# A change to a kernel

A Trainium2 kernel in Tile for eight cores. Each change is traced through the code before it is run; then its result is given, and at the end why.

## The inputs

From the reference program:

~~~python
kernel_name = 'mk_recurrent_d1_jaxref_r4_57ef6a'
~~~

The reference program's inputs, by name, type and shape, before any split over the cores:

~~~text
L0_attn_x: bfloat16 [4, 1024, 256]
L0_attn_Wq: bfloat16 [256, 1024]
L0_attn_bq: bfloat16 [1024]
L0_attn_Wkv: bfloat16 [256, 256]
L0_attn_bkv: bfloat16 [256]
L0_attn_Wo: bfloat16 [1024, 256]
L0_ffn_router_w: bfloat16 [256, 8]
L0_ffn_router_b: bfloat16 [8]
L0_ffn_w1: bfloat16 [8, 256, 1024]
L0_ffn_b1: bfloat16 [8, 1024]
L0_ffn_w2: bfloat16 [8, 1024, 256]
L0_ffn_b2: bfloat16 [8, 256]
~~~

## The kernel

This version passes the check below.

~~~python
import math
import ml_dtypes
import numpy as np
import concourse.bass as bass
import concourse.tile as tile
from concourse import libnrt, mybir
dt = mybir.dt
AF = mybir.ActivationFunctionType
ALU = mybir.AluOpType
AX = mybir.AxisListType
BF, F16, F32, I32, U32 = dt.bfloat16, dt.float16, dt.float32, dt.int32, dt.uint32
T, D, H, HD, E, FF = 1024, 256, 8, 128, 8, 1024
NB = T // 128
CAP = 512
SCALE = 1.0 / math.sqrt(HD)
NEG = -1.0e30
def input_shard_spec():
    return {"L0_attn_x": (("core_a", "core_b"), None, None)}
def _tables():
    pos = np.arange(T, dtype=np.float32)[:, None]
    inv = np.exp(-math.log(10000.0) * np.arange(0, HD, 2, dtype=np.float32) / HD).astype(np.float32)
    ang = pos * inv[None, :]
    pe = np.zeros((T, HD), np.float32)
    pe[:, 0::2] = np.sin(ang)
    pe[:, 1::2] = np.cos(ang)
    blk = pe.reshape(NB, 64, 2, HD).transpose(0, 2, 1, 3)
    pe_k = np.ascontiguousarray(blk.reshape(T, HD).T).astype(np.float16)
    pe_q = np.stack([np.ascontiguousarray(blk[:, h].reshape(512, HD).T) for h in range(2)]).astype(np.float16)
    r = np.arange(64)
    ktok = (2 * r[None, :] + np.arange(2)[:, None]).reshape(128)
    mask = np.zeros((2, 128, 192), np.float32)
    for h in range(2):
        m = np.where(ktok[None, :] > (2 * r + h)[:, None], NEG, 0.0)
        mask[h, :, 0:128] = np.concatenate([m, m])
        mask[h, :, 128:192] = m.T
    return pe_k, pe_q, mask.astype(ml_dtypes.bfloat16)
def kernel(tc, ins, outs):
    nc = tc.nc
    out = outs[0]
    x = ins["L0_attn_x"]
    pid = nc.partition_id()
    half = pid % 2
    pe_k_np, pe_q_np, mask_np = _tables()
    pe_k_d = nc.inline_tensor(pe_k_np, name="pe_k_table")
    pe_q_d = nc.inline_tensor(pe_q_np, name="pe_q_table")
    mask_d = nc.inline_tensor(mask_np, name="mask_table")
    with (
        tc.sbuf_pool(name="const", bufs=1) as cp,
        tc.sbuf_pool(name="work", bufs=2) as wp,
        tc.tile_pool(name="dr", bufs=1, space=bass.MemoryType.DRAM) as dp,
        tc.psum_pool(name="ps_v", bufs=3) as ps_v,
        tc.psum_pool(name="ps_t", bufs=1) as ps_t,
    ):
        V = nc.vector
        ps_s_cm = tc.psum_pool(name="ps_s", bufs=2)
        ps_s = ps_s_cm.__enter__()
        xk = cp.tile([128, NB, D], BF, name="xk", tag="ba")
        xv = x[0].rearrange("(g j r s) d -> g s r j d", g=2, r=64, s=2)
        for g in (1, 0):
            for s in range(2):
                eng = nc.sync if s == 0 else nc.scalar
                eng.dma_start(out=xk[64 * s:64 * s + 64, 4 * g:4 * g + 4, :], in_=xv[g, s])
        vec = cp.tile([128, 128], BF, name="vec")
        V.memset(vec[:], 0.0)
        wact = cp.tile([128, 1], F32, name="wact")
        V.memset(wact[:], 0.0)
        nc.scalar.activation(wact[:], wact[:], AF.Exp)
        wkv = cp.tile([128, 2, 256], BF, name="wkv")
        nc.sync.dma_start(out=wkv[:], in_=ins["L0_attn_Wkv"][:, :].rearrange("(k p) n -> p k n", p=128))
        wq = cp.tile([128, 2, 1024], BF, name="wq", tag="bb")
        nc.sync.dma_start(out=wq[:], in_=ins["L0_attn_Wq"][:, :].rearrange("(k p) n -> p k n", p=128))
        nc.scalar.dma_start(out=vec[0:8, :], in_=ins["L0_attn_bq"][:].rearrange("(a b) -> a b", b=128))
        nc.scalar.dma_start(out=vec[8:10, :], in_=ins["L0_attn_bkv"][:].rearrange("(a b) -> a b", b=128))
        nc.scalar.dma_start(out=vec[10:74, :], in_=ins["L0_ffn_b1"][:, :].rearrange("e (a b) -> (e a) b", b=128))
        nc.scalar.dma_start(out=vec[74:90, :], in_=ins["L0_ffn_b2"][:, :].rearrange("e (a b) -> (e a) b", b=128))
        peq = cp.tile([128, 512], F16, name="peq")
        nc.sync.dma_start(out=peq[:], in_=pe_q_d[bass.ds(half, 1)].rearrange("s p n -> (s p) n"))
        pek = cp.tile([128, T], F16, name="pek")
        nc.sync.dma_start(out=pek[:], in_=pe_k_d[:, :])
        xo = cp.tile([128, 4, D], BF, name="xo")
        nc.sync.dma_start(out=xo[:], in_=x[0].rearrange("(t p s) d -> s p t d", p=128, s=2)[bass.ds(half, 1)].rearrange("s p t d -> (s p) t d"))
        maskb = cp.tile([128, 192], BF, name="maskb")
        nc.sync.dma_start(out=maskb[:], in_=mask_d[bass.ds(half, 1)].rearrange("s p n -> (s p) n"))
        rw = cp.tile([128, 2, E], BF, name="rw")
        nc.sync.dma_start(out=rw[:], in_=ins["L0_ffn_router_w"][:, :].rearrange("(k p) e -> p k e", p=128))
        bvb = cp.tile([128, HD], BF, name="bvb")
        nc.sync.dma_start(out=bvb[:], in_=ins["L0_attn_bkv"][HD:2 * HD].partition_broadcast(128))
        rb = cp.tile([128, E], BF, name="rb")
        nc.sync.dma_start(out=rb[:], in_=ins["L0_ffn_router_b"][:].partition_broadcast(128))
        wo = cp.tile([128, H, D], BF, name="wo")
        w1 = cp.tile([128, E, 2, FF], BF, name="w1")
        w2 = cp.tile([128, E, 8, D], BF, name="w2")
        nc.sync.dma_start(out=wo[:], in_=ins["L0_attn_Wo"][:, :].rearrange("(h p) n -> p h n", p=128))
        for e in range(E):
            nc.sync.dma_start(out=w1[:, e], in_=ins["L0_ffn_w1"][e].rearrange("(k p) n -> p k n", p=128))
            nc.sync.dma_start(out=w2[:, e], in_=ins["L0_ffn_w2"][e].rearrange("(c p) n -> p c n", p=128))
        warm = cp.tile([128, 512], BF, name="warm")
        V.memset(warm[:], 0.0)
        wps0 = ps_t.tile([128, 512], F32, name="wps0", tag="pt")
        for i in range(26):
            nc.tensor.matmul(wps0[:], lhsT=warm[:, 0:128], rhs=warm[:], start=True, stop=True)
        mhalf = cp.tile([128, 12], F32, name="mhalf")
        nc.gpsimd.memset(mhalf[:], -0.5)
        id16 = cp.tile([128, 128], F16, name="id16")
        nc.gpsimd.memset(id16[:], 1.0)
        nc.gpsimd.affine_select(out=id16[:], in_=id16[:], pattern=[[-1, 128]], compare_op=ALU.is_equal, fill=0.0, base=0, channel_multiplier=1)
        idb = cp.tile([128, 128], BF, name="idb")
        V.tensor_copy(out=idb[:], in_=id16[:])
        mv = cp.tile([128, 12, 2], F32, name="mv")
        rstd = cp.tile([128, 12], F32, name="rstd")
        xn = cp.tile([128, NB, D], F16, name="xn", tag="bc")
        xno = cp.tile([128, 4, D], BF, name="xno")
        def ln_stats(src, base):
            for j in range(4):
                st = wp.tile([128, 6], F32, name="st", bufs=4)
                V.bn_stats(out=st[:], in_=src[:, j, :])
                V.bn_aggr(out=mv[:, base + j, :], in_=st[:])
            ve = wp.tile([128, 4], F32, name="ve")
            V.tensor_scalar(out=ve[:], in0=mv[:, base:base + 4, 1], scalar1=1e-5, scalar2=None, op0=ALU.add)
            nc.gpsimd.tensor_tensor(out=rstd[:, base:base + 4], in0=ve[:], in1=mhalf[:, base:base + 4], op=ALU.pow)
        def ln_apply(src, dst, base):
            for j in range(4):
                V.tensor_scalar(out=dst[:, j, :], in0=src[:, j, :], scalar1=mv[:, base + j, 0:1], scalar2=rstd[:, base + j:base + j + 1], op0=ALU.subtract, op1=ALU.mult)
        for g in (1, 0):
            ln_stats(xk[:, 4 * g:4 * g + 4, :], 4 * g)
        xnT = cp.tile([128, 2, T], F16, name="xnT", tag="bd")
        kT = cp.tile([128, T], F16, name="kT")
        v = cp.tile([128, NB, HD + 1], BF, name="v")
        nc.gpsimd.memset(v[:, :, HD:HD + 1], 1.0)
        vps = ps_v.tile([128, 128], BF, name="vps", tag="pv")
        nc.tensor.transpose(vps[:], vec[:], idb[:])
        vt = cp.tile([128, 128], F32, name="vt")
        ones = cp.tile([128, 128], BF, name="ones")
        nc.gpsimd.memset(ones[:], 1.0)
        maskT = cp.tile([128, H, 64], BF, name="maskT")
        nc.gpsimd.tensor_copy(out=maskT[:], in_=maskb[:, 128:192].unsqueeze(1).to_broadcast([128, H, 64]))
        q16 = cp.tile([128, NB, H, 64], F16, name="q16")
        h64 = half * 64
        def kproj(g):
            kp = ps_v.tile([128, 512], F32, name="kp", tag="pv")
            for k in range(2):
                nc.tensor.matmul(kp[:], lhsT=wkv[:, k, 0:128], rhs=xnT[:, k, 512 * g:512 * g + 512], start=(k == 0), stop=(k == 1))
            V.scalar_tensor_tensor(out=kT[:, 512 * g:512 * g + 512], in0=kp[:], scalar=vt[:, 8:9], in1=pek[:, 512 * g:512 * g + 512], op0=ALU.add, op1=ALU.add)
        def qproj(g, mode):
            for h2 in range(4):
                if mode == "pe":
                    qp = ps_s.tile([128, 2, 512], F32, name="qp", tag="sp")
                else:
                    qp = ps_v.tile([128, 2, 256], F32, name="qp", tag="pv")
                for a in range(2):
                    hd = 2 * h2 + a
                    act = mode == "pe" and a == 1
                    qv = qp[:, a, 0:256].rearrange("p (m c) -> p m c", c=64)
                    for k in range(2):
                        nc.tensor.matmul(qv, lhsT=wq[:, k, 128 * hd:128 * hd + 128], rhs=xnT[:, k, 512 * g:512 * g + 512].rearrange("p (m c) -> p m c", c=128)[:, :, bass.ds(h64, 64)], start=(k == 0), stop=(k == 1 and not act))
                    if act:
                        nc.tensor.matmul(qp[:, a, 0:256], lhsT=id16[:], rhs=peq[:, 256 * g:256 * g + 256], start=False, stop=True)
                        nc.scalar.activation(q16[:, 4 * g:4 * g + 4, hd, :], qv, AF.Identity, bias=vt[:, hd:hd + 1])
                    else:
                        V.scalar_tensor_tensor(out=q16[:, 4 * g:4 * g + 4, hd, :], in0=qv, scalar=vt[:, hd:hd + 1], in1=peq[:, 256 * g:256 * g + 256].rearrange("p (m c) -> p m c", c=64), op0=ALU.add, op1=ALU.add)
        def vproj(g):
            vp = ps_v.tile([128, 4, 128], F32, name="vp", tag="pv")
            for j in range(4):
                for k in range(2):
                    nc.tensor.matmul(vp[:, j, :], lhsT=xnT[:, k, 512 * g + 128 * j:512 * g + 128 * j + 128], rhs=wkv[:, k, 128:256], start=(k == 0), stop=(k == 1))
            V.tensor_tensor(out=v[:, 4 * g:4 * g + 4, 0:HD], in0=vp[:], in1=bvb[:].unsqueeze(1).to_broadcast([128, 4, HD]), op=ALU.add)
        for g in (1, 0):
            ln_apply(xk[:, 4 * g:4 * g + 4, :], xn[:, 4 * g:4 * g + 4, :], 4 * g)
            tp = ps_v.tile([128, 2, 512], F16, name="tp", tag="pv")
            for j in range(4):
                for k in range(2):
                    nc.tensor.transpose(tp[:, k, 128 * j:128 * j + 128], xn[:, 4 * g + j, 128 * k:128 * k + 128], id16[:])
            if g == 1:
                V.tensor_copy(out=vt[:], in_=vps[:])
            for k in range(2):
                eng = V.tensor_copy if k == 0 else nc.scalar.copy
                eng(xnT[:, k, 512 * g:512 * g + 512], tp[:, k, :])
            if g == 1:
                qproj(1, "pe")
        kproj(0)
        kproj(1)
        aT = cp.tile([128, 4, H, 128], BF, name="aT")
        s_sb = cp.tile([128, 4, D], BF, name="s_sb")
        rcall = cp.tile([128, 7, 4], F32, name="rcall")
        negc = cp.tile([128, 1], F32, name="negc")
        steps = []
        for m in range(NB - 1, 0, -1):
            js = list(range(m + 1))
            for i in range(0, m + 1, 2):
                steps.append((m, js[i:i + 2]))
        sidx = {m: [i for i, st_ in enumerate(steps) if st_[0] == m] for m in range(1, NB)}
        pts, pvs = {}, {}
        def scores(i):
            m, js = steps[i]
            sp = ps_s.tile([128, 2, 512], F32, name="sp")
            qv = q16[:, m, :, :].rearrange("p a c -> p (a c)")
            for a, j in enumerate(js):
                nc.tensor.matmul(sp[:, a, :], lhsT=kT[:, 128 * j:128 * j + 128], rhs=qv, start=True, stop=(j != m))
                if j == m:
                    nc.tensor.matmul(sp[:, a, :], lhsT=idb[:], rhs=maskT[:].rearrange("p a c -> p (a c)"), start=False, stop=True)
            if i == 0:
                cm = cp.tile([128, 1], BF, name="cm")
                V.tensor_reduce(out=cm[:], in_=sp[:, 0, :], op=ALU.max, axis=AX.X)
                cps = ps_t.tile([128, 1], F32, name="cps", tag="pt")
                nc.tensor.matmul(cps[:], lhsT=ones[:], rhs=cm[:], start=True, stop=True)
                V.tensor_scalar(out=negc[:], in0=cps[:], scalar1=-1.06 * SCALE / 128.0, scalar2=None, op0=ALU.mult)
            if js[0] == 0:
                pts[m] = wp.tile([128, NB, 512], BF, name="pt", tag="hh")
            n = len(js)
            nc.scalar.activation(pts[m][:, js[0]:js[0] + n, :], sp[:, 0:n, :], AF.Exp, bias=negc[:, 0:1], scale=SCALE)
        def values(m, u):
            p = u // 2
            if u % 2 == 0:
                pvs[m, p] = ps_v.tile([128, 2, HD + 1], F32, name=f"pv{p}", tag="pv")
            pv = pvs[m, p]
            for j in range(m + 1):
                nc.tensor.matmul(pv[:, u % 2, :], lhsT=pts[m][:, j, 128 * u:128 * u + 128], rhs=v[:, j, :], start=(j == 0), stop=(j == m))
            if u % 2 == 1:
                rc = rcall[:, m - 1, 2 * p:2 * p + 2]
                V.reciprocal(out=rc, in_=pv[:, :, HD])
                an = wp.tile([128, 2, HD], BF, name=f"an{p}", bufs=2)
                V.tensor_tensor(out=an[:], in0=pv[:, :, 0:HD], in1=rc.unsqueeze(2).to_broadcast([128, 2, HD]), op=ALU.mult)
                ans.setdefault(m, []).append(an)
        ans = {}
        def flush(m):
            tp = ps_t.tile([128, 4, 128], BF, name="atp", tag="pt")
            for u in range(4):
                nc.tensor.transpose(tp[:, u, :], ans[m][u // 2][:, u % 2, :], idb[:])
            t, q = m // 2, m % 2
            V.tensor_copy(out=aT[:, t, :, 64 * q:64 * q + 64], in_=tp[:].rearrange("p u (h c) -> p (u h) c", h=2))
        def exact_unit(m, hp, pT):
            n = 128 * (m + 1)
            sp = ps_s.tile([128, T], F32, name="spx", tag="sp")
            lhsT = q16[:, m, 2 * hp:2 * hp + 2, :].rearrange("p a c -> p (a c)")
            for c0 in range(0, n, 512):
                w = min(512, n - c0)
                nc.tensor.matmul(sp[:, c0:c0 + w], lhsT=lhsT, rhs=kT[:, c0:c0 + w], start=True, stop=(c0 + w != n))
            nc.tensor.matmul(sp[:, n - 128:n], lhsT=idb[:], rhs=maskb[:, 0:128], start=False, stop=True)
            nm = wp.tile([128, 1], F32, name="nm", bufs=4)
            V.tensor_reduce(out=nm[:], in_=sp[:, 0:n], op=ALU.max, axis=AX.X, negate=True)
            V.tensor_scalar(out=nm[:], in0=nm[:], scalar1=SCALE, scalar2=None, op0=ALU.mult)
            w = 1024 if m else 128
            pr = wp.tile([128, w], F16, name=f"pr{w}", tag="a1" if m else "pr", bufs=1 if m else 4)
            sm = wp.tile([128, 1], F32, name="sm", bufs=4)
            nc.scalar.activation(pr[:, 0:n], sp[:, 0:n], AF.Exp, bias=nm[:, 0:1], scale=SCALE, accum_out=sm[:])
            rc = wp.tile([128, 1], F32, name="rc", bufs=4)
            V.reciprocal(out=rc[:], in_=sm[:])
            V.tensor_scalar(out=pr[:, 0:n], in0=pr[:, 0:n], scalar1=rc[:, 0:1], scalar2=None, op0=ALU.mult)
            return pr
        def exact_t(m, hp, pr, pT):
            tp = ps_t.tile([128, NB, 128], F16, name="ptp", tag="pt")
            for j in range(m + 1):
                nc.tensor.transpose(tp[:, j, :], pr[:, 128 * j:128 * j + 128], id16[:])
            V.tensor_copy(out=pT[:, 0:m + 1, 128 * hp:128 * hp + 128], in_=tp[:, 0:m + 1, :])
        def exact_v(m, pT):
            ap_ = ps_v.tile([128, H, 64], F32, name="ap_", tag="pv")
            for j in range(m + 1):
                nc.tensor.matmul(ap_[:].rearrange("p h c -> p (h c)"), lhsT=v[:, j, 0:HD], rhs=pT[:, j, :], start=(j == 0), stop=(j == m))
            t, q = m // 2, m % 2
            V.tensor_copy(out=aT[:, t, :, 64 * q:64 * q + 64], in_=ap_[:])
        FB = {}
        def first_block(stage):
            if stage == 0:
                sp = ps_v.tile([128, 4, 128], F32, name="sp0", tag="pv")
                for u in range(4):
                    nc.tensor.matmul(sp[:, u, :], lhsT=q16[:, 0, 2 * u:2 * u + 2, :].rearrange("p a c -> p (a c)"), rhs=kT[:, 0:128], start=True, stop=False)
                    nc.tensor.matmul(sp[:, u, :], lhsT=idb[:], rhs=maskb[:, 0:128], start=False, stop=True)
                nm = cp.tile([128, 4], F32, name="nm0")
                V.tensor_reduce(out=nm[:], in_=sp[:], op=ALU.max, axis=AX.X, negate=True)
                V.tensor_scalar(out=nm[:], in0=nm[:], scalar1=SCALE, scalar2=None, op0=ALU.mult)
                pr = FB["pr"] = cp.tile([128, 4, 128], F16, name="pr0")
                sm = FB["sm"] = cp.tile([128, 4], F32, name="sm0")
                for u in range(4):
                    nc.scalar.activation(pr[:, u, :], sp[:, u, :], AF.Exp, bias=nm[:, u:u + 1], scale=SCALE, accum_out=sm[:, u:u + 1])
            elif stage == 1:
                pr, sm = FB["pr"], FB["sm"]
                rc = cp.tile([128, 4], F32, name="rc0")
                V.reciprocal(out=rc[:], in_=sm[:])
                V.tensor_tensor(out=pr[:], in0=pr[:], in1=rc[:].unsqueeze(2).to_broadcast([128, 4, 128]), op=ALU.mult)
            elif stage == 2:
                tp = ps_v.tile([128, 4, 128], F16, name="ptp0", tag="pv")
                for u in range(4):
                    nc.tensor.transpose(tp[:, u, :], FB["pr"][:, u, :], id16[:])
                V.tensor_copy(out=pT0[:, 0, :], in_=tp[:].rearrange("p u c -> p (u c)"))
            else:
                exact_v(0, pT0)
        def attn_exact(m):
            pT = cp.tile([128, NB, 512], F16, name="pT", tag="cs")
            for hp in range(4):
                exact_t(m, hp, exact_unit(m, hp, pT), pT)
            exact_v(m, pT)
        S4 = [128, 4, E]
        R = {}
        def router_a():
            R["tri"] = tri = cp.tile([128, 128], BF, name="tri")
            nc.gpsimd.affine_select(out=tri[:], in_=ones[:], pattern=[[1, 128]], compare_op=ALU.is_gt, fill=0.0, base=0, channel_multiplier=-1)
            R["io8"] = io8 = cp.tile([128, E], F32, name="io8")
            nc.gpsimd.iota(io8[:], pattern=[[1, E]], base=0, channel_multiplier=0, allow_small_or_imprecise_dtypes=True)
            R["iot"] = iot = cp.tile([128, T], F16, name="iot")
            nc.gpsimd.iota(iot[:], pattern=[[1, T]], base=0, channel_multiplier=0, allow_small_or_imprecise_dtypes=True)
            ln_stats(xo[:], 8)
            op_ = ps_v.tile([128, 2, 512], BF, name="op_", tag="pv")
            for t in range(4):
                for k in range(2):
                    nc.tensor.transpose(op_[:, k, 128 * t:128 * t + 128], xo[:, t, 128 * k:128 * k + 128], idb[:])
            xoT = cp.tile([128, 2, 512], BF, name="xoT", tag="fin")
            V.tensor_copy(out=xoT[:], in_=op_[:])
            rp = ps_v.tile([128, 5, E], F32, name="rp", tag="pv")
            for k in range(2):
                nc.tensor.matmul(rp[:, 4, :], lhsT=ones[:], rhs=rw[:, k, :], start=(k == 0), stop=(k == 1))
            for t in range(4):
                for k in range(2):
                    nc.tensor.matmul(rp[:, t, :], lhsT=xoT[:, k, 128 * t:128 * t + 128], rhs=rw[:, k, :], start=(k == 0), stop=(k == 1))
            rs_ = cp.tile([128, 5, E], F32, name="rs_")
            V.tensor_copy(out=rs_[:], in_=rp[:])
            lg = cp.tile(S4, F32, name="lg")
            tmp = cp.tile(S4, F32, name="tmp")
            V.tensor_tensor(out=tmp[:], in0=rs_[:, 4:5, :].to_broadcast(S4), in1=mv[:, 8:12, 0:1].to_broadcast(S4), op=ALU.mult)
            V.tensor_tensor(out=lg[:], in0=rs_[:, 0:4, :], in1=tmp[:], op=ALU.subtract)
            V.tensor_tensor(out=lg[:], in0=lg[:], in1=rstd[:, 8:12].unsqueeze(2).to_broadcast(S4), op=ALU.mult)
            V.tensor_tensor(out=lg[:], in0=lg[:], in1=rb[:].unsqueeze(1).to_broadcast(S4), op=ALU.add)
            R["mx"] = mx = cp.tile([128, 4, 8], F32, name="mx")
            ix = cp.tile([128, 4, 8], U32, name="ix")
            for t in range(4):
                V.max(out=mx[:, t, :], in_=lg[:, t, :])
                V.max_index(out=ix[:, t, :], in_max=mx[:, t, :], in_values=lg[:, t, :])
            ixf = cp.tile([128, 4, 2], F32, name="ixf")
            V.tensor_copy(out=ixf[:], in_=ix[:, :, 0:2])
            R["oh"] = oh = [cp.tile(S4, F32, name=f"oh{i}") for i in range(2)]
            for i in range(2):
                V.tensor_tensor(out=oh[i][:], in0=io8[:].unsqueeze(1).to_broadcast(S4), in1=ixf[:, :, i:i + 1].to_broadcast(S4), op=ALU.is_equal)
            R["keep"] = keep = cp.tile(S4, BF, name="keep")
            V.tensor_tensor(out=keep[:], in0=oh[0][:], in1=oh[1][:], op=ALU.add)
            ln_apply(xo[:], xno[:], 8)
        def router_b():
            keep, oh, tri = R["keep"], R["oh"], R["tri"]
            cpz = ps_v.tile([128, 5, E], F32, name="cpz", tag="pv")
            for t in range(4):
                for u in range(t):
                    nc.tensor.matmul(cpz[:, t, :], lhsT=ones[:], rhs=keep[:, u, :], start=(u == 0), stop=False)
                nc.tensor.matmul(cpz[:, t, :], lhsT=tri[:], rhs=keep[:, t, :], start=(t == 0), stop=True)
            for t in range(4):
                nc.tensor.matmul(cpz[:, 4, :], lhsT=ones[:], rhs=keep[:, t, :], start=(t == 0), stop=(t == 3))
            sc = [cp.tile([128, 16], F32, name=f"sc{i}") for i in range(4)]
            for i in range(4):
                nc.gpsimd.memset(sc[i][:], 0.0)
            V.tensor_copy(out=sc[0][:, 8:16], in_=cpz[:, 4, :])
            for i in range(3):
                V.tensor_tensor(out=sc[i + 1][:, 8:16], in0=sc[i][:, 8:16], in1=sc[i][:, 8 - (1 << i):16 - (1 << i)], op=ALU.add)
            R["ni"] = ni = cp.tile([128, 16], I32, name="ni")
            base = sc[3][:, 7:15]
            pos = cp.tile(S4, F32, name="pos")
            V.tensor_tensor(out=pos[:], in0=cpz[:, 0:4, :], in1=base.unsqueeze(1).to_broadcast(S4), op=ALU.add)
            R["pf"], R["si"] = [], []
            for i in range(2):
                V.tensor_tensor(out=oh[i][:], in0=oh[i][:], in1=pos[:], op=ALU.mult)
                pf = cp.tile([128, 4], F32, name=f"pf{i}")
                V.tensor_reduce(out=pf[:], in_=oh[i][:], op=ALU.add, axis=AX.X)
                si = cp.tile([128, 4], U32, name=f"si{i}")
                V.tensor_copy(out=si[:], in_=pf[:])
                R["pf"].append(pf)
                R["si"].append(si)
            sent = []
            for t in range(4):
                for i in range(2):
                    d = nc.gpsimd.indirect_dma_start(out=xdr[:, :], out_offset=bass.IndirectOffsetOnAxis(ap=R["si"][i][:, t:t + 1], axis=0), in_=xno[:, t, :], in_offset=None)
                    for p in sent:
                        tc.declare_no_dep(d.ins, p.ins, reason="the slots of all scatters are distinct rows")
                    sent.append(d)
            for i in range(2):
                nc.gpsimd.memset(yTe[i][:], 0.0)
            nc.gpsimd.memset(xsT[:, :, T:], 0.0)
            V.tensor_scalar(out=ni[:, 0:8], in0=sc[0][:, 8:16], scalar1=1.0, scalar2=None, op0=ALU.max)
            V.tensor_copy(out=ni[:, 8:16], in_=base)
            R["xg"] = xg = cp.tile([128, 8, D], BF, name="xg", tag="ba")
            rd = nc.sync.dma_start(out=xg[:], in_=xdr[:, :].rearrange("(c p) d -> p c d", p=128))
            for p in sent:
                tc.add_manual_dep(rd.ins, p.ins.name, mybir.DependencyInfo(mybir.DependencyClass.Sync, mybir.DependencyReason.DATA), reason="reads the rows of every scatter")
            mx = R["mx"]
            gd = cp.tile([128, 4], F32, name="gd")
            V.tensor_tensor(out=gd[:], in0=mx[:, :, 1], in1=mx[:, :, 0], op=ALU.subtract)
            ge = cp.tile([128, 4], F32, name="ge")
            nc.scalar.activation(ge[:], gd[:], AF.Exp)
            R["g"] = g = [cp.tile([128, 4], F32, name=f"g{i}") for i in range(2)]
            V.tensor_scalar(out=g[0][:], in0=ge[:], scalar1=1.0, scalar2=None, op0=ALU.add)
            V.reciprocal(out=g[0][:], in_=g[0][:])
            V.tensor_tensor(out=g[1][:], in0=g[0][:], in1=ge[:], op=ALU.mult)
        ct = cp.tile([128, 4, T], F16, name="ct", tag="ct")
        CS = {}
        def gate_rows(t):
            a1 = wp.tile([128, T], F16, name="a1", bufs=1)
            V.tensor_scalar(out=ct[:, t, :], in0=R["iot"][:], scalar1=R["pf"][0][:, t:t + 1], scalar2=R["g"][0][:, t:t + 1], op0=ALU.is_equal, op1=ALU.mult)
            V.tensor_scalar(out=a1[:], in0=R["iot"][:], scalar1=R["pf"][1][:, t:t + 1], scalar2=R["g"][1][:, t:t + 1], op0=ALU.is_equal, op1=ALU.mult)
            V.tensor_tensor(out=ct[:, t, :], in0=ct[:, t, :], in1=a1[:], op=ALU.add)
        def gate_cols(i):
            if i == 0:
                CS["cs"] = cp.tile([128, 8, 4, 128], F16, name="cs", tag="cs")
            cs = CS["cs"]
            tp = ps_v.tile([128, 2, 4, 128], F16, name="ctp", tag="pv")
            for a in range(2):
                for t in range(4):
                    nc.tensor.transpose(tp[:, a, t, :], ct[:, t, 256 * i + 128 * a:256 * i + 128 * a + 128], id16[:])
            V.tensor_copy(out=cs[:, 2 * i:2 * i + 2], in_=tp[:])
        xsT = cp.tile([128, 2, T + CAP], BF, name="xsT")
        yT = cp.tile([128, 2, T + CAP], BF, name="yT")
        def dispatch(i):
            tp = ps_v.tile([128, 2, 512], BF, name="xtp", tag="pv")
            for k in range(2):
                for c in range(4):
                    nc.tensor.transpose(tp[:, k, 128 * c:128 * c + 128], R["xg"][:, 4 * i + c, 128 * k:128 * k + 128], idb[:])
            for k in range(2):
                eng = V.tensor_copy if k == 0 else nc.scalar.copy
                eng(xsT[:, k, 512 * i:512 * i + 512], tp[:, k, :])
        engs = {"pe": nc.tensor, "act": nc.scalar, "dve": nc.vector}
        ET = {"pe": mybir.EngineType.PE, "act": mybir.EngineType.Activation, "dve": mybir.EngineType.DVE}
        regs, bases = {}, {}
        def load_counts():
            why = "counts are clamped to at least 1 and at most 512 tokens route to one expert"
            _, cv = nc.values_load_multi_w_load_instructions(R["ni"][0:1, 0:8], engines=list(ET.values()), min_val=1, max_val=CAP, skip_runtime_bounds_check_because=why)
            _, bv = nc.values_load_multi_w_load_instructions(R["ni"][0:1, 8:16], engines=list(ET.values()) + [mybir.EngineType.Pool], min_val=0, max_val=T, skip_runtime_bounds_check_because="prefix sums of the counts, which add up to 1024")
            for nm, eng in engs.items():
                for e0 in (0, 4):
                    rr_ = [eng.shape_register(e0 + i) for i in range(4)]
                    eng.move_shape(rr_, [[(1, cv[e0 + i])] for i in range(4)])
                    for i in range(4):
                        regs[nm, e0 + i] = rr_[i]
            for e in range(E):
                bases[e] = bv[e]
        def dyn(ap, nm, e):
            return ap.shape_from_register(regs[nm, e])
        hhs, xss, P = {}, {}, {}
        yTe = [cp.tile([128, 2, CAP], BF, name=f"yTe{i}") for i in range(2)]
        def up(e, c2):
            if c2 == 0:
                hhs[e] = wp.tile([128, 8, CAP], BF, name="hh", tag="hh")
                xss[e] = wp.tile([128, 2, CAP], BF, name="xs", bufs=3)
                eng = nc.gpsimd if e > 1 else V
                eng.tensor_copy(out=xss[e][:], in_=xsT[:, :, bass.ds(bases[e], CAP)])
            hh = hhs[e]
            for a in range(2):
                c = 2 * c2 + a
                hp = P["h"].tile([128, CAP], F32, name="hp", tag="hp")
                for k in range(2):
                    nc.tensor.matmul(dyn(hp[:], "pe", e), lhsT=w1[:, e, k, 128 * c:128 * c + 128], rhs=dyn(xss[e][:, k, :], "pe", e), start=(k == 0), stop=(k == 1))
                b = vt[:, 10 + 8 * e + c:11 + 8 * e + c]
                if a == 0:
                    nc.scalar.activation(dyn(hh[:, c, :], "act", e), dyn(hp[:], "act", e), AF.Relu, bias=b)
                else:
                    V.tensor_scalar(out=dyn(hh[:, c, :], "dve", e), in0=dyn(hp[:], "dve", e), scalar1=b, scalar2=0.0, op0=ALU.add, op1=ALU.max)
        yps = {}
        def down(e, k, hf):
            if hf == 0:
                yps[e, k] = ps_v.tile([128, CAP], F32, name="yp", tag="pv")
            yp = yps[e, k]
            for c in range(4 * hf, 4 * hf + 4):
                nc.tensor.matmul(dyn(yp[:], "pe", e), lhsT=w2[:, e, c, 128 * k:128 * k + 128], rhs=dyn(hhs[e][:, c, :], "pe", e), start=(c == 0), stop=(c == 7))
            if hf == 1:
                b = vt[:, 74 + 2 * e + k:75 + 2 * e + k]
                if k == 0:
                    nc.scalar.activation(dyn(yTe[e % 2][:, k, :], "act", e), dyn(yp[:], "act", e), AF.Identity, bias=b)
                else:
                    V.tensor_scalar(out=dyn(yTe[e % 2][:, k, :], "dve", e), in0=dyn(yp[:], "dve", e), scalar1=b, scalar2=None, op0=ALU.add)
                    V.tensor_copy(out=yT[:, :, bass.ds(bases[e], CAP)], in_=yTe[e % 2][:])
        xdr = dp.tile([T, D], BF, name="xdr")
        for i in sidx[7]:
            scores(i)
            if i == 1:
                vproj(0)
                router_a()
            if i == 2:
                qproj(0, "dve")
                vproj(1)
        pT0 = cp.tile([128, 1, 512], F16, name="pT0")
        for m in range(NB - 1, 0, -1):
            nxt = list(sidx[m - 1]) if m > 1 else []
            for u in range(4):
                if nxt and (u == 0 or len(nxt) >= 4 - u):
                    scores(nxt.pop(0))
                values(m, u)
                if u == 1 and m + 1 in ans:
                    flush(m + 1)
                if m == 7 and u == 0:
                    router_b()
                if m == 6 and u < 2:
                    first_block(u)
                if m == 5 and u < 2:
                    first_block(2 + u)
                if m == 3:
                    gate_rows(u)
            for i in nxt:
                scores(i)
        flush(1)
        rr = cp.tile([128, 2], F32, name="rr")
        rcv = rcall[:].rearrange("p m u -> p (m u)")
        V.tensor_reduce(out=rr[:, 0:1], in_=rcv, op=ALU.min, axis=AX.X)
        V.tensor_reduce(out=rr[:, 1:2], in_=rcv, op=ALU.max, axis=AX.X)
        okt = cp.tile([128, 2], F32, name="okt")
        V.tensor_scalar(out=okt[:, 0:1], in0=rr[:, 0:1], scalar1=1e-35, scalar2=None, op0=ALU.is_ge)
        V.tensor_scalar(out=okt[:, 1:2], in0=rr[:, 1:2], scalar1=1e25, scalar2=None, op0=ALU.is_le)
        okb = cp.tile([128, 1], BF, name="okb")
        V.tensor_tensor(out=okb[:], in0=okt[:, 0:1], in1=okt[:, 1:2], op=ALU.mult)
        okp = ps_t.tile([128, 1], F32, name="okp", tag="pt")
        nc.tensor.matmul(okp[:], lhsT=ones[:], rhs=okb[:], start=True, stop=True)
        bad = cp.tile([128, 1], I32, name="bad")
        V.tensor_scalar(out=bad[:], in0=okp[:], scalar1=127.5, scalar2=None, op0=ALU.is_lt)
        def proj(t):
            wps = ps_v.tile([128, D], F32, name="wps", tag="pv")
            for hd in range(H):
                nc.tensor.matmul(wps[:], lhsT=aT[:, t, hd, :], rhs=wo[:, hd, :], start=(hd == 0), stop=(hd == H - 1))
            nc.scalar.mul(s_sb[:, t, :], wps[:], 0.5)
        flag = nc.values_load(bad[0:1, 0:1], min_val=0, max_val=1)
        with tc.If(flag > 0, preferred_fallthrough_block=False):
            for m in range(NB - 1, 0, -1):
                attn_exact(m)
        ps_s_cm.__exit__(None, None, None)
        ps_h_cm = tc.psum_pool(name="ps_h", bufs=4)
        P["h"] = ps_h_cm.__enter__()
        load_counts()
        dispatch(0)
        dispatch(1)
        recv = [cp.tile([128, 8, D], BF, name=f"recv{t}", tag="b"+"abcd"[t]) for t in range(4)]
        for r in recv:
            nc.gpsimd.memset(r[:], 0.0)
        for c2 in range(4):
            up(0, c2)
        for e in range(E):
            for c2 in range(4):
                if e + 1 < E:
                    up(e + 1, c2)
                down(e, c2 // 2, c2 % 2)
            if e < 4:
                proj(3 - e)
            else:
                gate_cols(e - 4)
        yr = cp.tile([128, 8, D], BF, name="yr")
        for i in range(4):
            tp = ps_v.tile([128, 2, D], BF, name="ytp", tag="pv")
            for a in range(2):
                for k in range(2):
                    nc.tensor.transpose(tp[:, a, 128 * k:128 * k + 128], yT[:, k, 256 * i + 128 * a:256 * i + 128 * a + 128], idb[:])
            if i % 2 == 0:
                V.tensor_copy(out=yr[:, 2 * i:2 * i + 2, :], in_=tp[:])
            else:
                nc.scalar.copy(yr[:, 2 * i:2 * i + 2, :], tp[:])
        fin = cp.tile([128, 4, D], BF, name="fin", tag="fin")
        ov = out[:, :, :].rearrange("b (t p s) d -> t p b (s d)", t=4, s=2)
        for t in (3, 2, 1, 0):
            o2 = P["h"].tile([128, D], F32, name="o2", tag="hp")
            o = o2[:]
            for c in range(8):
                nc.tensor.matmul(o, lhsT=CS["cs"][:, c, t, :], rhs=yr[:, c, :], start=(c == 0), stop=(c == 7))
            th = wp.tile([128, D], F32, name="th")
            nc.scalar.activation(th[:], o, AF.Tanh, scale=0.5)
            u = wp.tile([128, D], F32, name="u")
            V.scalar_tensor_tensor(out=u[:], in0=th[:], scalar=1.0, in1=o, op0=ALU.add, op1=ALU.mult)
            V.tensor_tensor(out=u[:], in0=u[:], in1=s_sb[:, t, :], op=ALU.mult)
            V.tensor_tensor(out=fin[:, t, :], in0=u[:], in1=xo[:, t, :], op=ALU.add)
        with tc.collective(replica_groups=[list(range(8))], shared_outs=[r[:] for r in recv], sems=4) as cc:
            for arm in tc.SwitchCoreId([mybir.EngineType.Pool], n=256):
                rank = arm.logical % 8
                phys = [libnrt.logical_to_physical_core_id(arm.logical - rank + r, arm.node_id_4, trn_type="TRN2") for r in range(8)]
                masks = [libnrt.get_dma_mask_from_physical(p, phys[0]) for p in phys]
                root = libnrt.PhysicalAddress.from_phys(phys[0])
                for t in (3, 2, 1, 0):
                    cc.remote_dma(recv[t][:, rank, :], fin[:, t, :], remote_sem=cc.sems[t], pid=root.pnc, routing_id=root.rid, dma_engine_mask=masks[rank])
                if rank == 0:
                    for t in (3, 2, 1, 0):
                        cc.wait_inc(cc.sems[t], sum(m.bit_count() for m in masks), acquire=[recv[t][:]])
        for t in (3, 2, 1, 0):
            nc.sync.dma_start(out=ov[t], in_=recv[t][:].rearrange("p (b s) d -> p b (s d)", s=2))
        ps_h_cm.__exit__(None, None, None)
~~~

## The check

Each version is built for the chip and then run in the instruction-level simulator with its race detector on. The run must end, and the outputs must be finite and agree with the reference within bounds. A version can fail by a data race, a semaphore race, a deadlock, NaN or inf, wrong values, a read of memory that it has not written, or a refusal by the build. The simulator fills memory that was never written with NaN and refuses most reads of bytes that still belong to an earlier tile. Tile gives a tile its slot at its first write; tiles of one tag take their slots in the order in which the code first writes them, while other ready work may be reordered; a deadlock over slots is found when the kernel is built.

## Change 1, to the kernel above

~~~diff
--- before.py
+++ after.py
@@ -32,7 +32,7 @@
     for h in range(2):
         m = np.where(ktok[None, :] > (2 * r + h)[:, None], NEG, 0.0)
         mask[h, :, 0:128] = np.concatenate([m, m])
-        mask[h, :, 128:192] = m.T
+        mask[h, :, 128:192] = np.where(m.T < 0, 0.0, 1.0)
     return pe_k, pe_q, mask.astype(ml_dtypes.bfloat16)
 def kernel(tc, ins, outs):
     nc = tc.nc
@@ -118,9 +118,9 @@
             ve = wp.tile([128, 4], F32, name="ve")
             V.tensor_scalar(out=ve[:], in0=mv[:, base:base + 4, 1], scalar1=1e-5, scalar2=None, op0=ALU.add)
             nc.gpsimd.tensor_tensor(out=rstd[:, base:base + 4], in0=ve[:], in1=mhalf[:, base:base + 4], op=ALU.pow)
-        def ln_apply(src, dst, base):
+        def ln_apply(src, dst, base, eng=V):
             for j in range(4):
-                V.tensor_scalar(out=dst[:, j, :], in0=src[:, j, :], scalar1=mv[:, base + j, 0:1], scalar2=rstd[:, base + j:base + j + 1], op0=ALU.subtract, op1=ALU.mult)
+                eng.tensor_scalar(out=dst[:, j, :], in0=src[:, j, :], scalar1=mv[:, base + j, 0:1], scalar2=rstd[:, base + j:base + j + 1], op0=ALU.subtract, op1=ALU.mult)
         for g in (1, 0):
             ln_stats(xk[:, 4 * g:4 * g + 4, :], 4 * g)
         xnT = cp.tile([128, 2, T], F16, name="xnT", tag="bd")
@@ -179,7 +179,7 @@
                 qproj(1, "pe")
         kproj(0)
         kproj(1)
-        aT = cp.tile([128, 4, H, 128], BF, name="aT")
+        aT = cp.tile([128, H, NB, 64], BF, name="aT")
         s_sb = cp.tile([128, 4, D], BF, name="s_sb")
         rcall = cp.tile([128, 7, 4], F32, name="rcall")
         negc = cp.tile([128, 1], F32, name="negc")
@@ -195,9 +195,7 @@
             sp = ps_s.tile([128, 2, 512], F32, name="sp")
             qv = q16[:, m, :, :].rearrange("p a c -> p (a c)")
             for a, j in enumerate(js):
-                nc.tensor.matmul(sp[:, a, :], lhsT=kT[:, 128 * j:128 * j + 128], rhs=qv, start=True, stop=(j != m))
-                if j == m:
-                    nc.tensor.matmul(sp[:, a, :], lhsT=idb[:], rhs=maskT[:].rearrange("p a c -> p (a c)"), start=False, stop=True)
+                nc.tensor.matmul(sp[:, a, :], lhsT=kT[:, 128 * j:128 * j + 128], rhs=qv, start=True, stop=True)
             if i == 0:
                 cm = cp.tile([128, 1], BF, name="cm")
                 V.tensor_reduce(out=cm[:], in_=sp[:, 0, :], op=ALU.max, axis=AX.X)
@@ -208,6 +206,8 @@
                 pts[m] = wp.tile([128, NB, 512], BF, name="pt", tag="hh")
             n = len(js)
             nc.scalar.activation(pts[m][:, js[0]:js[0] + n, :], sp[:, 0:n, :], AF.Exp, bias=negc[:, 0:1], scale=SCALE)
+            if js[-1] == m:
+                nc.gpsimd.tensor_tensor(out=pts[m][:, m, :], in0=pts[m][:, m, :], in1=maskT[:].rearrange("p a c -> p (a c)"), op=ALU.mult)
         def values(m, u):
             p = u // 2
             if u % 2 == 0:
@@ -226,38 +226,11 @@
             tp = ps_t.tile([128, 4, 128], BF, name="atp", tag="pt")
             for u in range(4):
                 nc.tensor.transpose(tp[:, u, :], ans[m][u // 2][:, u % 2, :], idb[:])
-            t, q = m // 2, m % 2
-            V.tensor_copy(out=aT[:, t, :, 64 * q:64 * q + 64], in_=tp[:].rearrange("p u (h c) -> p (u h) c", h=2))
-        def exact_unit(m, hp, pT):
-            n = 128 * (m + 1)
-            sp = ps_s.tile([128, T], F32, name="spx", tag="sp")
-            lhsT = q16[:, m, 2 * hp:2 * hp + 2, :].rearrange("p a c -> p (a c)")
-            for c0 in range(0, n, 512):
-                w = min(512, n - c0)
-                nc.tensor.matmul(sp[:, c0:c0 + w], lhsT=lhsT, rhs=kT[:, c0:c0 + w], start=True, stop=(c0 + w != n))
-            nc.tensor.matmul(sp[:, n - 128:n], lhsT=idb[:], rhs=maskb[:, 0:128], start=False, stop=True)
-            nm = wp.tile([128, 1], F32, name="nm", bufs=4)
-            V.tensor_reduce(out=nm[:], in_=sp[:, 0:n], op=ALU.max, axis=AX.X, negate=True)
-            V.tensor_scalar(out=nm[:], in0=nm[:], scalar1=SCALE, scalar2=None, op0=ALU.mult)
-            w = 1024 if m else 128
-            pr = wp.tile([128, w], F16, name=f"pr{w}", tag="a1" if m else "pr", bufs=1 if m else 4)
-            sm = wp.tile([128, 1], F32, name="sm", bufs=4)
-            nc.scalar.activation(pr[:, 0:n], sp[:, 0:n], AF.Exp, bias=nm[:, 0:1], scale=SCALE, accum_out=sm[:])
-            rc = wp.tile([128, 1], F32, name="rc", bufs=4)
-            V.reciprocal(out=rc[:], in_=sm[:])
-            V.tensor_scalar(out=pr[:, 0:n], in0=pr[:, 0:n], scalar1=rc[:, 0:1], scalar2=None, op0=ALU.mult)
-            return pr
-        def exact_t(m, hp, pr, pT):
-            tp = ps_t.tile([128, NB, 128], F16, name="ptp", tag="pt")
-            for j in range(m + 1):
-                nc.tensor.transpose(tp[:, j, :], pr[:, 128 * j:128 * j + 128], id16[:])
-            V.tensor_copy(out=pT[:, 0:m + 1, 128 * hp:128 * hp + 128], in_=tp[:, 0:m + 1, :])
-        def exact_v(m, pT):
+            V.tensor_copy(out=aT[:, :, m, :], in_=tp[:].rearrange("p u (h c) -> p (u h) c", h=2))
+        def exact_v0(pT):
             ap_ = ps_v.tile([128, H, 64], F32, name="ap_", tag="pv")
-            for j in range(m + 1):
-                nc.tensor.matmul(ap_[:].rearrange("p h c -> p (h c)"), lhsT=v[:, j, 0:HD], rhs=pT[:, j, :], start=(j == 0), stop=(j == m))
-            t, q = m // 2, m % 2
-            V.tensor_copy(out=aT[:, t, :, 64 * q:64 * q + 64], in_=ap_[:])
+            nc.tensor.matmul(ap_[:].rearrange("p h c -> p (h c)"), lhsT=v[:, 0, 0:HD], rhs=pT[:, 0, :], start=True, stop=True)
+            V.tensor_copy(out=aT[:, :, 0, :], in_=ap_[:])
         FB = {}
         def first_block(stage):
             if stage == 0:
@@ -283,12 +256,44 @@
                     nc.tensor.transpose(tp[:, u, :], FB["pr"][:, u, :], id16[:])
                 V.tensor_copy(out=pT0[:, 0, :], in_=tp[:].rearrange("p u c -> p (u c)"))
             else:
-                exact_v(0, pT0)
-        def attn_exact(m):
+                exact_v0(pT0)
+        def attn_exact_all():
             pT = cp.tile([128, NB, 512], F16, name="pT", tag="cs")
-            for hp in range(4):
-                exact_t(m, hp, exact_unit(m, hp, pT), pT)
-            exact_v(m, pT)
+            slide = cp.tile([128, 15, 128], BF, name="slide", tag="bd")
+            nc.gpsimd.memset(slide[:, 0:7, :], 0.0)
+            nc.gpsimd.tensor_copy(out=slide[:, 7, :], in_=maskb[:, 0:128])
+            nc.gpsimd.memset(slide[:, 8:15, :], NEG)
+            sv = slide[:].rearrange("p b c -> p (b c)")
+            with tc.For_i(1, NB) as m:
+                for hp in range(4):
+                    sps = []
+                    mx2 = wp.tile([128, 2], F32, name="mx2")
+                    for a in range(2):
+                        sp = P["h"].tile([128, 512], F32, name="spx", tag="hp")
+                        lhsT = q16[:, bass.ds(m, 1), 2 * hp:2 * hp + 2, :].rearrange("p m a c -> p (m a c)")
+                        nc.tensor.matmul(sp[:], lhsT=lhsT, rhs=kT[:, 512 * a:512 * a + 512], start=True, stop=False)
+                        nc.tensor.matmul(sp[:], lhsT=idb[:], rhs=sv[:, bass.ds((7 - m) * 128 + 512 * a, 512)], start=False, stop=True)
+                        V.tensor_reduce(out=mx2[:, a:a + 1], in_=sp[:], op=ALU.max, axis=AX.X)
+                        sps.append(sp)
+                    nm = wp.tile([128, 1], F32, name="nm")
+                    V.tensor_reduce(out=nm[:], in_=mx2[:], op=ALU.max, axis=AX.X, negate=True)
+                    V.tensor_scalar(out=nm[:], in0=nm[:], scalar1=SCALE, scalar2=None, op0=ALU.mult)
+                    pr = wp.tile([128, T], F16, name="pr", tag="a1", bufs=1)
+                    sm = wp.tile([128, 2], F32, name="sm")
+                    for a in range(2):
+                        nc.scalar.activation(pr[:, 512 * a:512 * a + 512], sps[a][:], AF.Exp, bias=nm[:, 0:1], scale=SCALE, accum_out=sm[:, a:a + 1])
+                    rc = wp.tile([128, 1], F32, name="rc")
+                    V.tensor_reduce(out=rc[:], in_=sm[:], op=ALU.add, axis=AX.X)
+                    V.reciprocal(out=rc[:], in_=rc[:])
+                    V.tensor_scalar(out=pr[:], in0=pr[:], scalar1=rc[:, 0:1], scalar2=None, op0=ALU.mult)
+                    tp = ps_t.tile([128, NB, 128], F16, name="ptp", tag="pt")
+                    for j in range(NB):
+                        nc.tensor.transpose(tp[:, j, :], pr[:, 128 * j:128 * j + 128], id16[:])
+                    V.tensor_copy(out=pT[:, :, 128 * hp:128 * hp + 128], in_=tp[:])
+                ap_ = ps_v.tile([128, 512], F32, name="apx", tag="pv")
+                for j in range(NB):
+                    nc.tensor.matmul(ap_[:], lhsT=v[:, j, 0:HD], rhs=pT[:, j, :], start=(j == 0), stop=(j == NB - 1))
+                V.tensor_copy(out=aT[:, :, bass.ds(m, 1), :].rearrange("p h m c -> p h (m c)"), in_=ap_[:].rearrange("p (h c) -> p h c", c=64))
         S4 = [128, 4, E]
         R = {}
         def router_a():
@@ -304,7 +309,7 @@
                 for k in range(2):
                     nc.tensor.transpose(op_[:, k, 128 * t:128 * t + 128], xo[:, t, 128 * k:128 * k + 128], idb[:])
             xoT = cp.tile([128, 2, 512], BF, name="xoT", tag="fin")
-            V.tensor_copy(out=xoT[:], in_=op_[:])
+            nc.scalar.copy(xoT[:], op_[:])
             rp = ps_v.tile([128, 5, E], F32, name="rp", tag="pv")
             for k in range(2):
                 nc.tensor.matmul(rp[:, 4, :], lhsT=ones[:], rhs=rw[:, k, :], start=(k == 0), stop=(k == 1))
@@ -331,7 +336,7 @@
                 V.tensor_tensor(out=oh[i][:], in0=io8[:].unsqueeze(1).to_broadcast(S4), in1=ixf[:, :, i:i + 1].to_broadcast(S4), op=ALU.is_equal)
             R["keep"] = keep = cp.tile(S4, BF, name="keep")
             V.tensor_tensor(out=keep[:], in0=oh[0][:], in1=oh[1][:], op=ALU.add)
-            ln_apply(xo[:], xno[:], 8)
+            ln_apply(xo[:], xno[:], 8, nc.gpsimd)
         def router_b():
             keep, oh, tri = R["keep"], R["oh"], R["tri"]
             cpz = ps_v.tile([128, 5, E], F32, name="cpz", tag="pv")
@@ -386,6 +391,7 @@
             V.reciprocal(out=g[0][:], in_=g[0][:])
             V.tensor_tensor(out=g[1][:], in0=g[0][:], in1=ge[:], op=ALU.mult)
         ct = cp.tile([128, 4, T], F16, name="ct", tag="ct")
+        CS = {}
         CS = {}
         def gate_rows(t):
             a1 = wp.tile([128, T], F16, name="a1", bufs=1)
@@ -489,6 +495,7 @@
                     gate_rows(u)
             for i in nxt:
                 scores(i)
+        load_counts()
         flush(1)
         rr = cp.tile([128, 2], F32, name="rr")
         rcv = rcall[:].rearrange("p m u -> p (m u)")
@@ -506,21 +513,13 @@
         def proj(t):
             wps = ps_v.tile([128, D], F32, name="wps", tag="pv")
             for hd in range(H):
-                nc.tensor.matmul(wps[:], lhsT=aT[:, t, hd, :], rhs=wo[:, hd, :], start=(hd == 0), stop=(hd == H - 1))
+                nc.tensor.matmul(wps[:], lhsT=aT[:, hd, 2 * t:2 * t + 2, :].rearrange("p m c -> p (m c)"), rhs=wo[:, hd, :], start=(hd == 0), stop=(hd == H - 1))
             nc.scalar.mul(s_sb[:, t, :], wps[:], 0.5)
-        flag = nc.values_load(bad[0:1, 0:1], min_val=0, max_val=1)
-        with tc.If(flag > 0, preferred_fallthrough_block=False):
-            for m in range(NB - 1, 0, -1):
-                attn_exact(m)
         ps_s_cm.__exit__(None, None, None)
         ps_h_cm = tc.psum_pool(name="ps_h", bufs=4)
         P["h"] = ps_h_cm.__enter__()
-        load_counts()
         dispatch(0)
         dispatch(1)
-        recv = [cp.tile([128, 8, D], BF, name=f"recv{t}", tag="b"+"abcd"[t]) for t in range(4)]
-        for r in recv:
-            nc.gpsimd.memset(r[:], 0.0)
         for c2 in range(4):
             up(0, c2)
         for e in range(E):
@@ -528,10 +527,18 @@
                 if e + 1 < E:
                     up(e + 1, c2)
                 down(e, c2 // 2, c2 % 2)
-            if e < 4:
-                proj(3 - e)
-            else:
+            if e == 1:
+                flag = nc.values_load(bad[0:1, 0:1], min_val=0, max_val=1)
+                with tc.If(flag > 0, preferred_fallthrough_block=False):
+                    attn_exact_all()
+            if 2 <= e < 6:
+                proj(5 - e)
+            if e >= 4:
                 gate_cols(e - 4)
+            if e == 6:
+                recv = [cp.tile([128, 8, D], BF, name=f"recv{t}", tag="b"+"abcd"[t]) for t in range(4)]
+                for r in recv:
+                    nc.gpsimd.memset(r[:], 0.0)
         yr = cp.tile([128, 8, D], BF, name="yr")
         for i in range(4):
             tp = ps_v.tile([128, 2, D], BF, name="ytp", tag="pv")
~~~

### Trace

1. Hunks in order.
- `_tables`: mask columns 128:192 become 0/1 instead of NEG/0.
- `ln_apply` gains `eng=V`; `router_a` passes `nc.gpsimd`.
- `aT` becomes `[128, H, NB, 64]`; its writers and `proj` are re-indexed.
- `scores`: the mask matmul is dropped and a GpSimd multiply on `pts[m][:, m, :]` is added.
- `exact_unit`, `exact_t`, `exact_v` are removed; `exact_v0` and `attn_exact_all` appear, with `slide` (tag "bd"), `pT` (tag "cs"), `spx` (tag "hp"), `pr` (tag "a1") and a `For_i`.
- `xoT` copy moves to ScalarE. A second `CS = {}` appears.
- `load_counts()` moves before `flush(1)`; the `If` moves to the end of e == 1; `proj` runs at e = 2..5; `recv` and its memsets move to e == 6.

2. Mask table. `m` is 64 queries by 128 keys, so `m.T` is `[128, 64]`, and `np.where(m.T < 0, 0.0, 1.0)` gives 1 where allowed. Who reads columns 128:192? Only `maskT`, copied from `maskb[:, 128:192]`. `first_block` and `slide` read `maskb[:, 0:128]`, still additive. No reader mixes the two forms.

3. Scores. Is every accumulation group still closed? The single matmul has `start=True, stop=True`, so each bank half is complete. m = 7: steps are [0,1],[2,3],[4,5],[6,7]; the last has `js[-1] == 7` and multiplies block 7. m = 6: the last step is [6] and multiplies block 6. m = 1: [0,1] multiplies block 1. Exactly one multiply per m, after the Exp that wrote it in the code.

4. The multiply's operands: `pts[m]` and `maskT` are SBUF, both bf16 `[128, 512]`; GpSimd touches no PSUM. `values` reads `pts[m]` later, and Tile tracks the write, so PE waits for Pool. The multiply is in place on the same partitions.

5. Could exponentials of masked entries overflow, making inf times 0? `negc` subtracts 1.06 times a mean of row maxima taken at i == 0 from key block 0, which was never masked for m = 7. Future keys in the diagonal block have scores of the same kind as the permitted nearby keys, including the diagonal key with its full positional product. bf16 has fp32's exponent range, and the accepted denominators reach about 1e35. With these inputs an overflow confined to masked keys is not suggested by the code. After the multiply, masked weights are exactly 0, as before.

6. `ln_apply` on GpSimd. `src` is `xo`, `dst` is `xno`, scalars `mv` and `rstd` are SBUF `[128, 1]`. All are SBUF, one partition to itself, with no cross-core reading. `xno` is then read by the scatters, issued from the same engine; the data dependency through `xno` carries the wait. The default `eng=V` binds after `V = nc.vector`.

7. `nc.scalar.copy(xoT[:], op_[:])` reads a 2 KiB bf16 PSUM tile into SBUF; ScalarE may read any dtype from PSUM. The closing line is that `rp` reads `xoT` under the same name.

8. `aT` layout. Old element (t, h, 64q + c) is new (h, m = 2t + q, c). `flush(m)` writes `aT[:, :, m, :]` from `(u h) c`, i.e. 8 heads by 64. `exact_v0` writes m = 0. `proj(t)` reads `aT[:, hd, 2 * t:2 * t + 2, :]`, merged to 128 contiguous columns. t = 0 takes m 0 and 1; t = 3 takes 6 and 7. Every m from 0 to 7 is written by flush or stage 3 before proj. The same bytes in the same order.

9. `load_counts` earlier. It reads `R["ni"]`, whose two halves are written in `router_b` during m = 7, u = 0, well before. The registers now live across the `If`. Does anything in the `If` rewrite shape registers? `attn_exact_all` uses no `shape_register`. It adds a loop register and offset temporaries on top of 16 counts and bases plus the flag. The size of the register file is something the Trainium skill does not say; the growth is a few.

10. The exact loop, numerically. `For_i(1, NB)` gives m = 1..7. m = 7: window start 0 for a = 0 covers slide blocks 0..3, zeros; a = 1 starts at 512, blocks 4..7, with the triangle at key block 7. m = 4: start 384, blocks 3..6; a = 1 gives 7..10, triangle on key block 4, NEG on 5..7. m = 1: start 768, blocks 6..9, triangle on key 1; a = 1 starts at 1280 and ends at 1792 of 1920. In bounds. Keys past m get exp of a huge negative, 0.

11. Operands there. `lhsT` merges `(m a c)` with m of size 1; the `xo` load already merges a size-one dim of non-matching stride, so this form has a working counterpart in the code. `aT[:, :, bass.ds(m, 1), :]` merges m stride 64 with c 64, contiguous. Each `spx` is 512 fp32, one bank; `ptp` is 8 × 128 fp16, 2048 bytes, one bank; `apx` is one bank. Whether `7 - m` and a two-argument `For_i` build lies in builder lines not printed.

12. PSUM pools. `ps_s` (2 bufs of 2 banks) closes before `ps_h` (4) opens; 3 + 1 + 4 = 8 banks. `spx` needs `P["h"]`, set before e == 1. At e == 1 all `hp` tiles of `up(2, *)` and both `yp` of e = 1 have had their last readers in the code, so no slot is held open over the block. Inside a trip two `spx` are live at once against 4 slots.

13. Slots. "cs": `pT`, then `cs` at e = 4, in code order. "bd": `xnT` (4096 bytes), `slide` 15 × 128 × 2 = 3840, then `recv3` (4096) at e == 6; `xnT`'s last readers `qproj(0)` and `vproj` are far earlier. "a1": four `a1` from `gate_rows`, then `pr`, same 2048 bytes, bufs=1; each `pr` is finished by its transposes before the next first write. "ba": `xk`, `xg`, `recv0`; `xg` ends in `dispatch(1)`. No cycle. Growth is a few bytes of `mx2`, with smaller `nm`, `rc`, `sm` rings.

14. Can a peer's remote write reach `recv` before the later memset? `recv` is in `shared_outs`, and the collective's ready signals are what peers wait for; the memsets precede the collective in code and Tile orders them. Rank 0's wait on `cc.sems[t]` is unaltered.

15. `If` placement. `flag` reads `bad`, computed after `flush(1)`. The first `proj` is at e = 2, after the block; nothing reads `aT` before. `gate_cols(0)` at e = 4 through (3) at e = 7 precede the `CS["cs"]` reads. The duplicate `CS = {}` runs before any use, so nothing is lost. PE order with `down` is only delayed.

16. Weighing. No data fault emerged. The riskiest new access is the in-place Pool multiply on `pts[m][:, m, :]`, closed by `values` reading the same tracked tile afterwards; next is the register-offset loop, whose windows stay inside 1920 columns. Residual doubt is a build refusal in the `If` with its nested loop. The forecast is a pass.

Verdict before the run: it passes the check (chance of passing: 77 in 100).

### Result

The version passed the check.

## Why change 1 passed

A near version deadlocked:

~~~text
concourse.bass_interp.DeadlockException: Deadlock detected!
Tile slide_1177 (needed by I-1175, BassTileConditionalBlock from kernel.py::535) is waiting for a slot of tag 'bd' of pool 'const' (bufs=1); all of that tag's slots are held by recv3_1009.
Tile xs_1533 (needed by I-1534, InstTensorCopy from kernel.py::444) is waiting for a slot of tag 'xs' (without tag= or offset=, a tile's tag is its name) of pool 'work' (bufs=3); all of that tag's slots are held by xs_1324, xs_1390, xs_1456.
If the tiles on a line above must be live at the same time, raise bufs= for their tag or give some of them another tag.
[cut]
~~~

From that version to this one:

~~~diff
--- before.py
+++ after.py
@@ -521,7 +521,4 @@
         dispatch(0)
         dispatch(1)
-        recv = [cp.tile([128, 8, D], BF, name=f"recv{t}", tag="b"+"abcd"[t]) for t in range(4)]
-        for r in recv:
-            nc.gpsimd.memset(r[:], 0.0)
         for c2 in range(4):
             up(0, c2)
@@ -539,4 +536,8 @@
             if e >= 4:
                 gate_cols(e - 4)
+            if e == 6:
+                recv = [cp.tile([128, 8, D], BF, name=f"recv{t}", tag="b"+"abcd"[t]) for t in range(4)]
+                for r in recv:
+                    nc.gpsimd.memset(r[:], 0.0)
         yr = cp.tile([128, 8, D], BF, name="yr")
         for i in range(4):
~~~

The weakest place is tag "bd" of pool `const`, with one slot. It serves `xnT`, then `slide` (inside the `If` at `e == 1`), then `recv3`, whose tag is `"b"+"abcd"[3]`. The section "The check" gives the rule: a slot is taken at the first write, and tiles of one tag are first written in code order.

Here `if e == 6:` puts the `recv` memsets after the conditional block, so `slide` takes the slot once `xnT` is done and gives it up before `recv3`.

The near version ran the same memsets before `up(0, c2)`, so `recv3` came first. Its last reader is the closing `nc.sync.dma_start(out=ov[t], in_=recv[t]...)`, which follows the remote sends of `fin`. `fin` needs `s_sb` from `proj`, and `proj` reads `aT`, which the `If` may write. The block thus waited for a slot whose release depends on the block.

The message names this pair: `slide_1177`, needed by I-1175, a BassTileConditionalBlock, against `recv3_1009`. The `xs_1533` line is likely a consequence, work queued behind the stalled block.

In the starting kernel `recv` also stood before `up`, but its exact path came before `recv` and used no "bd" tile. The deadlock is found at build, so nothing reaches a chip.

The trace in hindsight. No step's conclusion proved false here; step 3's "each bank half" is loose, since `sp[:, a, :]` holds 512 fp32 values, which is a whole bank of the two-bank tile. Step 13 decided it: it lists "bd" as `xnT`, `slide`, then `recv3` "at e == 6", which is the order of the code (4096, 3840 and 4096 bytes, recounted). It gave the point one line, and step 16 ranked the in-place Pool multiply as riskier.

Step 11 left `7 - m` and the two-argument `For_i` to unprinted builder lines, and step 9 left the register count open; the passing build settles both. Step 5 guessed that masked exponentials do not overflow on these inputs, and the passing run shows nothing against it. Whether the run took the exact path at all is not shown, so step 10's windows rest on arithmetic alone.

To carry over. When a conditional block gains a tile in a one-slot tag that is shared with a tile living to the kernel's end, check that the long-lived tile's first write comes after the block in the code.
